# A change to a kernel

A Trainium2 kernel in raw Bass. Each change is traced through the code before it is run; then its result is given, and at the end why.

## The inputs

From the reference program:

~~~python
kernel_name = 'mk_seq_preln_d1_jaxref_r8_a8cc95'
~~~

The reference program's inputs, by name, type and shape:

~~~text
L0_attn_x: float32 [1, 2048, 256]
L0_attn_w_qkv: float32 [384, 256]
L0_attn_w_proj: float32 [256, 256]
L0_attn_q_gain: float32 [16]
L0_ffn_w_router: float32 [256, 8]
L0_ffn_w1: float32 [8, 256, 176]
L0_ffn_w2: float32 [8, 176, 256]
L0_ffn_w3: float32 [8, 256, 176]
L0_ffn_ws1: float32 [256, 352]
L0_ffn_ws2: float32 [352, 256]
L0_ffn_ws3: float32 [256, 352]
~~~

## The kernel

This version passes the check below. Parts that the changes do not touch are left out, as marked.

~~~python
from contextlib import ExitStack
import numpy as np
import concourse.bass as bass
from concourse import mybir
ALU = mybir.AluOpType
ACT = mybir.ActivationFunctionType
AX = mybir.AxisListType.X
F32 = mybir.dt.float32
F32R = mybir.dt.float32r
BF16 = mybir.dt.bfloat16
I32 = mybir.dt.int32
P = 128
T = 2048
D = 256
KD = D // P
NT = T // P
CH = 512
TPC = CH // P
NC = T // CH
NH, NKV, HD = 16, 4, 16
HPG = NH // NKV
QKV = (NH + 2 * NKV) * HD
HS = HPG + 1
SLOT = 64
PAIRS = HPG // 2
VW = 32
GROUP = 128
E, F, FS = 8, 176, 352
FH = F // 2
UP = 2 * F
SH = -(-FS // P)
FLAT = NC * SH
TILES = (2 * T - E) // P + E
NYO = 4
SPARE = TILES - 2 * T // P
ROWS = E * T + SPARE * P
PADS = 15
ID, WEIGHT = D, D + 1
ROW = D + 2
RMS_EPS = 1.1920929e-07
LN_EPS = 1e-05
SCALE = HD ** -0.5
SMALL_STEPS = 11
EXP_LOW, EXP_HIGH = -80.0, 70.0
NPB = 4
NSB = 3
LAG = 2
UNITS = [(j, kt) for j in range(NC) for kt in range(TPC * (j + 1))]
NU = len(UNITS)
LAST_OF = [max(u for u, (c, _) in enumerate(UNITS) if c == j) for j in range(NC)]
ROUNDS = NC
QKD = (HS + 1) * HD
HI, LO = 0, 1
Q_PARTS, K_PARTS = (HI, LO, HI), (HI, HI, LO)
MOVES = 2 * len(Q_PARTS) + len(K_PARTS)
K_BY_ACT = 2
# ... lines 57 to 66 left out
FIRST_GROUP = {
    7: [("round", 0, 2)], 8: [("out", 0, 0)], 12: [("out", 0, 1)], 14: [("round", 0, 3)],
    24: [("out", 0, 2)], **{30 + 2 * r: [("round", 1, r)] for r in range(ROUNDS)}, NU - 1: [("weights",)],
}
MID_GROUP = {1: [("out", 1, 3)], 4: [("out", 0, 0)], 12: [("out", 0, 1)], 24: [("out", 0, 2)], **NEXT_ROUNDS}
LAST_GROUP = {
    1: [("out", 1, 3)], 4: [("out", 0, 0)], 5: [("step", 0, 0)], 6: [("step", 1, 0)], 8: [("step", 2, 0)],
    9: [("step", 3, 0)], 12: [("out", 0, 1)], 14: [("step", 4, 0)], 15: [("step", 5, 0)], 16: [("step", 0, 1)],
    17: [("step", 1, 1)], 18: [("step", 6, 0)], 19: [("step", 2, 1)], 20: [("step", 3, 1)], 22: [("step", 7, 0)],
    24: [("out", 0, 2)], 26: [("step", 4, 1)], 27: [("step", 5, 1)], 28: [("step", 0, 2)], 29: [("step", 1, 2)],
    30: [("step", 6, 1)], 31: [("step", 2, 2)], 32: [("step", 3, 2)], 34: [("step", 7, 1)], 37: [("step", 4, 2)],
}
STEPS = 8
AFTER = {
    (0, 0): [("out", 0, 3), ("step", 5, 2)], (1, 0): [("step", 6, 2), ("step", 0, 3), ("step", 1, 3)],
    (2, 0): [("step", 2, 3)], (2, 1): [("step", 3, 3)], (3, 0): [("step", 7, 2)],
    (5, 0): [("step", 4, 3), ("step", 5, 3)], (6, 0): [("step", 6, 3)], (7, 1): [("step", 7, 3)],
# ... lines 84 to 86 left out
X_FIRST = 2
X_MID = X_FIRST + uses(FIRST_GROUP)
X_LAST = X_MID + (NKV - 2) * uses(MID_GROUP)
def round_use(g, c):
    if g == 0 and c < X_FIRST:
        return c + 1
    schedule, base = (FIRST_GROUP, X_FIRST) if g < 2 else (MID_GROUP, X_MID + (g - 2) * uses(MID_GROUP))
    before = [v for u in sorted(schedule) for v in schedule[u]]
    return base + before.index(("round", min(g, 1), c)) + 1
# ... lines 96 to 110 left out
def build(nc, x, w_qkv, w_proj, q_gain, w_router, w1, w2, w3, ws1, ws2, ws3, rope_cos, rope_sin, out):
    x_t = x.rearrange("a (t p) d -> (a p) t d", p=P)
    out_t = out.rearrange("a (t p) d -> (a p) t d", p=P)
    with ExitStack() as ctx:
        def sb(name, shape, dt, where=ctx):
            return where.enter_context(nc.sbuf_tensor(name, shape, dt))
        def sem(name):
            return ctx.enter_context(nc.semaphore(name))
# ... lines 119 to 122 left out
        before_b = sb("before_b", [P, P], BF16)
        ones_b = sb("ones_b", [P, P], BF16)
        levels = sb("levels", [P, NT], F32)
        numbers = sb("numbers", [P, TILES], F32)
        bases = sb("bases", [P, E], F32)
        wpT = sb("wpT", [P, KD, D], F32R)
        wr_f = sb("wr_f", [P, KD, E], F32)
        wr = sb("wr", [P, KD, 2, E], F32R)
        stats = sb("stats", [P, NT, 6], F32)
        y_scale = sb("y_scale", [P, NT], F32)
        sc = sb("sc", [P, 4, TPC, E], F32)
        sel_b = sb("sel_b", [P, TPC + 1, E], BF16)
        choice = sb("choice", [P, 2, TPC, E], F32)
        picked = sb("picked", [P, 2, TPC, E], F32)
        cw = sb("cw", [P, 3, TPC], F32)
        ints = sb("ints", [P, TILES], I32)
        slots = sb("slots", [P, 2, 2, TPC], I32)
        reach = sb("reach", [P, E], F32)
        tl = sb("tl", [P, 3, E], F32)
        te = sb("te", [P, 2, TILES], F32)
        tile_e = sb("tile_e", [P, TILES], I32)
        tile_r = sb("tile_r", [P, TILES], I32)
        mv = sb("mv", [P, NT, 2], F32)
        sm = sb("sm", [P, 5, NT * HS], F32)
        x_aff = sb("x_aff", [P, 2, NT], F32)
        y_sb = sb("y_sb", [P, NT, D], F32)
        v_sb = sb("v_sb", [P, NT, VW], F32)
        o_sb = sb("o_sb", [P, CH], F32)
        rec = sb("rec", [P, TPC, HPG], F32)
        attn = ExitStack()
        prob = sb("prob", [P, NPB, HPG, CH], F32, attn)
        qk = sb("qk", [P, 2, PAIRS + 1, T], F32R, attn)
        attn.close()
        w2_parts = sb("w2_parts", [P, 2, E, 2, D], F32R)
        sil = sb("sil", [P, 2, CH], F32)
        hid = sb("hid", [P, 2, CH], F32)
        hid_hi = sb("hid_hi", [P, 2, CH], F32R)
        hid_lo = sb("hid_lo", [P, 2, CH], F32R)
        tail = ExitStack()
        xs_3 = sb("xs_3", [P, 2, TPC, ROW], F32, tail)
# ... lines 163 to 168 left out
        sb("hold_xs_3", [P, 2 * TPC * ROW - 8 * P * KD], F32, last)
# ... lines 170 to 172 left out
        xs_0 = sb("xs_0", [P, 2, TPC, ROW], F32, last)
        cmp_ = sb("cmp_", [P, 2, TPC, E, E], F32, last)
        xs_1 = sb("xs_1", [P, 2, TPC, ROW], F32, last)
        last.close()
        moe = ExitStack()
        xg = sb("xg", [P, NXG, ROW], F32, moe)
# ... lines 179 to 184 left out
        sb("hold_parity", [P, (PAIRS + 1) * T], F32)
        prep = ExitStack()
        qkv = sb("qkv", [P, NT, QKV], F32, prep)
        over = ExitStack()
        x_sb = sb("x_sb", [P, NT, D], F32, over)
        over.close()
        qT = sb("qT", [P, 2, T], F32R, prep)
        wk_a = sb("wk_a", [P, NT, HS, HD], F32, prep)
        wk_b = sb("wk_b", [P, NT, HS + 1, HD], F32, prep)
        wk_c = sb("wk_c", [P, NT, HS, HD], F32, prep)
        part1 = sb("part1", [P, QKV * D // P], BF16, prep)
        part2 = sb("part2", [P, QKV * D // P + QKV * D // P // GROUP], BF16, prep)
        xT_hi = sb("xT_hi", [P, 2, KD, CH], F32R, prep)
        xT_lo = sb("xT_lo", [P, 2, KD, CH], F32R, prep)
        tern = sb("tern", [P, 2, 3, D], BF16, prep)
        wload = sb("wload", [P, 2, 3, D], F32, prep)
        wb_proj = sb("wb_proj", [P, 2 * D], BF16, prep)
        cos_sb = sb("cos_sb", [P, NT, HD], F32, prep)
        sin_sb = sb("sin_sb", [P, NT, HD], F32, prep)
        gain = sb("gain", [P, NH], F32, prep)
        shift = sb("shift", [P, NH], F32, prep)
        small_w = sb("small_w", [P, 3, NH], F32, prep)
# ... lines 207 to 214 stand in the diff
        over_x2.close()
        x2T = sb("x2T", [P, NC, 2, KD, CH], F32R)
        w13_hi = sb("w13_hi", [P, KD, E, UP], F32R)
        w13_lo = sb("w13_lo", [P, KD, E, UP], F32R)
        ws_hi = sb("ws_hi", [P, KD, 2, FS], F32R)
        ws_lo = sb("ws_lo", [P, KD, 2, FS], F32R)
        ws2_hi = sb("ws2_hi", [P, SH, D], F32R)
        ws2_lo = sb("ws2_lo", [P, SH, D], F32R)
        stage = sb("stage", [P, NST, PIECE_COLS], F32)
        x2T_hi, x2T_lo = ([x2T[:, NC - 1 - j, h] for j in range(NC)] for h in range(2))
        ps = ctx.enter_context(nc.psum_tensor("ps", [P, 8, CH], F32))
        O_BANK, X_BANK = 6, 7
        xb = ps[:, X_BANK, :].bitcast(BF16)
        ld_w = [sem("ld_w_qkv"), sem("ld_w_proj")]
        ld_x = [sem(f"ld_x{c}") for c in range(NC)]
# ... lines 230 to 233 left out
        consts = sem("consts")
# ... lines 235 to 256 left out
        ld_first_k = [sem(f"ld_first_k{c}") for c in range(K_BY_ACT)]
        x_full = sem("x_full")
        x_free = sem("x_free")
        v_ready = sem("v_ready")
        s_ready = sem("s_ready")
        exp_done = sem("exp_done")
        mask_done = sem("mask_done")
        pv_done = sem("pv_done")
        o_copied = sem("o_copied")
        piece_hi = sem("piece_hi")
        piece_done = sem("piece_done")
        yT_hi_ready = sem("yT_hi_ready")
        x2_ready = sem("x2_ready")
        x2T_hi_ready = sem("x2T_hi_ready")
        logit_ready = sem("logit_ready")
        score_ready = sem("score_ready")
# ... lines 273 to 279 stand in the diff
        sent = [sem(f"sent{j}") for j in range(NC)]
        h1_ready = sem("h1_ready")
        h3_ready = sem("h3_ready")
        sil_ready = sem("sil_ready")
        hid_ready = sem("hid_ready")
        hid_hi_ready = sem("hid_hi_ready")
        hid_lo_ready = sem("hid_lo_ready")
        down_done = sem("down_done")
        evicted = sem("evicted")
        rows_ready = sem("rows_ready")
        experts_ready = sem("experts_ready")
        ld_xg = [sem(f"ld_xg{i}") for i in range(NXG)]
        xt_psum = sem("xt_psum")
        xt_hi_ready = sem("xt_hi_ready")
        xt_lo_ready = sem("xt_lo_ready")
        up_psum = sem("up_psum")
        sil2_ready = sem("sil2_ready")
        hid2_ready = sem("hid2_ready")
        ht_psum = sem("ht_psum")
        ht_hi_ready = sem("ht_hi_ready")
        ht_lo_ready = sem("ht_lo_ready")
        y_psum = sem("y_psum")
        yl_ready = sem("yl_ready")
        yo_ready = sem("yo_ready")
        landed = [sem(f"landed{i}") for i in range(NYO)]
        ld_fin = [sem(f"ld_fin{c}") for c in range(NC)]
        fin_ready = sem("fin_ready")
        rows_d = nc.dram_tensor("rows_by_expert", (ROWS, ROW), F32, kind="Internal").ap()
        pair_d = nc.dram_tensor("pair_out", (2 * T + ROWS, D), F32, kind="Internal").ap()
        qk_f, qT_f, shT_f = (t[:].bitcast(F32) for t in (qk, qT, shT))
        def move_q(queue, g, c, hf, want, done):
            cs = slice(c * CH, (c + 1) * CH)
            for n, part in enumerate(Q_PARTS):
                if part == want:
                    queue.dma_start(qk_f[n:P:4, (g + 1) % 2, hf, cs],
                                    qT_f[2 * HD * hf:2 * HD * (hf + 1), part, cs]).then_inc(done, 16)
        def move_k(queue, g, c, want, done):
            cs = slice(c * CH, (c + 1) * CH)
            for n, part in enumerate(K_PARTS):
                if part == want:
                    queue.dma_start(qk_f[n:P:4, (g + 1) % 2, PAIRS, cs], qT_f[HPG * HD:QKD, part, cs]).then_inc(done, 16)
        def step_use(n, j):
            return X_LAST + ORDER.index(("step", n, j)) + 1
        def bank_of(use):
            after_attention = use - X_LAST - len(ORDER) + uses(AFTER)
            return O_BANK if after_attention > 1 and after_attention % 2 == 0 else X_BANK
        def line(ap):
            return ap.rearrange("p t h d -> p (t h d)")
# ... lines 328 to 332 left out
        def piece_parts(n):
            buf = stage[:, n % NST, :]
            kind, *at = PIECES[n]
            if kind == "shared":
                k, = at
                return [(buf[:, 0:2 * FS].rearrange("p (w f) -> p w f", w=2), ws_hi[:, k], ws_lo[:, k])]
            if kind == "shared down":
# ... lines 340 to 342 left out
            if kind == "up":
# ... lines 344 to 355 left out
        def _(sp):
            sp.dma_start(x_sb[:, 0:TPC, :], x_t[:, 0:TPC, :]).then_inc(ld_x[0], 16)
            sp.dma_start(wload[:, 0, :, :], w_qkv.rearrange("(r p) d -> p r d", p=P)).then_inc(ld_w[0], 16)
            for c in range(1, NC):
                sp.dma_start(x_sb[:, TPC * c:TPC * (c + 1), :], x_t[:, TPC * c:TPC * (c + 1), :]).then_inc(ld_x[c], 16)
            sp.dma_start(gain[:], q_gain.partition_broadcast(P)).then_inc(ld_small, 16)
            sp.dma_start(wr_f[:], w_router.rearrange("(k p) e -> p k e", p=P)).then_inc(ld_small, 16)
            sp.dma_start(cos_sb[:], rope_cos.rearrange("(t p) d -> p t d", p=P)).then_inc(ld_small, 16)
            sp.dma_start(sin_sb[:], rope_sin.rearrange("(t p) d -> p t d", p=P)).then_inc(ld_small, 16)
            sp.dma_start(wload[:, 1, 0:2, :], w_proj.rearrange("(r p) d -> p r d", p=P)).then_inc(ld_w[1], 16)
            def move_shifts(g):
                for hf in range(2):
                    half, row = divmod((2 * g + hf) * 2 * HD, P)
                    sp.dma_start(qk_f[3:P:4, (g + 1) % 2, hf, :].rearrange("p (a c) -> p a c", c=P),
                                 shT_f[row:row + 2 * HD, half, :].unsqueeze(1).broadcast_to([2 * HD, T // P, P])
                                 ).then_inc(ld_qk[0], 16)
            def move(g, c):
                if g == 0 and c == 0:
                    move_shifts(g)
                for want, ready, at in ((HI, hi_taken, NC * g + c + 1), (LO, x_free, round_use(g, c))):
                    sp.wait_ge(ready, at)
                    for hf in range(2):
                        move_q(sp, g, c, hf, want, ld_qk[c])
                    if g > 0 or c >= K_BY_ACT:
# ... lines 380 to 407 stand in the diff
            sp.dma_start(res[:], x_t[:, 0:TPC, :]).then_inc(ld_res, 16)
            sp.wait_ge(x_free, X_LAST)
            for c in range(NC):
                sp.wait_ge(ld_qk[c], moved(NKV - 1, c))
            for n, (kind, *at) in enumerate(PIECES):
                if n >= NST:
                    sp.wait_ge(piece_done, n - NST + 1)
                buf, done = stage[:, n % NST, :], ld_stage[n % NST]
                if kind == "shared":
                    k, = at
                    for w, src in enumerate((ws1, ws3)):
                        sp.dma_start(buf[:, w * FS:(w + 1) * FS], src[k * P:(k + 1) * P, :]).then_inc(done, 16)
                elif kind == "shared down":
                    for m in range(SH):
                        r = shared_rows(m)
                        sp.dma_start(buf[0:r, m * D:(m + 1) * D], ws2[m * P:m * P + r, :]).then_inc(done, 16)
                elif kind == "up":
                    w, k, half = at
                    sp.dma_start(buf[:, 0:E // 2 * F].rearrange("p (e f) -> p e f", f=F),
                                 (w1, w3)[w][half * E // 2:(half + 1) * E // 2, k * P:(k + 1) * P, :].rearrange(
                                     "e d f -> d e f")).then_inc(done, 16)
                else:
                    h, pair = at
                    sp.dma_start(buf[0:FH, 0:2 * D].rearrange("p (e d) -> p e d", d=D),
                                 w2[2 * pair:2 * pair + 2, h * FH:(h + 1) * FH, :].rearrange("e f d -> f e d")
                                 ).then_inc(done, 16)
                if n in RES_AFTER:
                    j = RES_AFTER[n]
                    sp.wait_ge(x_free, step_use(3, j - 1))
                    sp.dma_start(res[:], x_t[:, j * TPC:(j + 1) * TPC, :]).then_inc(ld_res, 16)
            sp.wait_ge(rows_ready, 1)
            for j in range(NC):
                sp.wait_ge(sent[j], 16 * 2 * TPC)
            for i in range(TILES):
                row = nc.sync.value_load(tile_r[0:1, i:i + 1], min_val=0, max_val=ROWS - P)
                if i >= NXG:
                    last_use = i - NXG
                    sp.wait_ge(landed[last_use % NYO], 16 * (last_use // NYO + 1))
                sp.dma_start(xg[:, i % NXG, :], rows_d[bass.ds(row, P), :]).then_inc(ld_xg[i % NXG], 16)
            for b in range(NYO):
                sp.wait_ge(landed[b], 16 * len(range(b, TILES, NYO)))
            for c in range(NC):
                for w in range(2):
                    sp.dma_start(yfin[:, c, w], pair_d[w * T + c * CH:w * T + (c + 1) * CH, :].rearrange(
                        "(t p) d -> p t d", p=P)).then_inc(ld_fin[c], 16)
            for c in range(NC):
                sp.wait_ge(fin_ready, c + 1)
                sp.dma_start(out_t[:, c * TPC:(c + 1) * TPC, :], y_sb[:, c * TPC:(c + 1) * TPC, :]).then_inc(st_out, 16)
            sp.wait_ge(st_out, 16 * NC)
        @block.gpsimd
        def _(pool):
            nc.gpsimd.memset(ident[:], 0.0).then_inc(consts, 1)
            nc.gpsimd.memset(ident_b[:], 0.0).then_inc(consts, 1)
            for t in (below, upto, before_b, ones_b):
                nc.gpsimd.memset(t[:], 1.0).then_inc(consts, 1)
            for t in (v_sb, sel_b, pads, shift_rows):
                nc.gpsimd.memset(t[:], 0.0).then_inc(consts, 1)
            pool.wait_ge(consts, 10)
            nc.gpsimd.memset(v_sb[:, :, HD:HD + 1], 1.0).then_inc(consts, 1)
            for t in (ident, ident_b):
                nc.gpsimd.affine_select(out=t[:], in_=t[:], compare_op=ALU.not_equal, fill=1.0, base=0,
                                        pattern=[[-1, P]], channel_multiplier=1).then_inc(consts, 1)
            for t, keep in ((below, ALU.is_gt), (upto, ALU.is_ge)):
                nc.gpsimd.affine_select(out=t[:], in_=t[:], compare_op=keep, fill=0.0, base=0,
                                        pattern=[[1, E], [-1, E]], channel_multiplier=0).then_inc(consts, 1)
# ... lines 473 to 479 stand in the diff
                nc.gpsimd.tensor_copy(to, ints[:, 0:n]).then_inc(consts, 1)
                pool.wait_ge(consts, numbered + 3)
                numbered += 2
            assert numbered == CONSTS - 2
            nc.gpsimd.tensor_copy(reach[:], bases[:]).then_inc(consts, 1)
            pool.wait_ge(ld_small, 64)
            steps = {"n": 0}
            def small(ins):
                steps["n"] += 1
                ins.then_inc(small_done, 1)
                pool.wait_ge(small_done, steps["n"])
            G = nc.gpsimd
            bound, minus, over = small_w[:, 0, :], small_w[:, 1, :], small_w[:, 2, :]
            small(G.tensor_scalar(bound, gain[:], float(HD), 0.0, ALU.mult, ALU.max))
            small(G.tensor_scalar(minus, gain[:], -float(HD), 0.0, ALU.mult, ALU.max))
            small(G.tensor_tensor(bound, bound, minus, ALU.add))
            small(G.tensor_scalar(over, bound, -2.0, (EXP_HIGH - EXP_LOW) / SCALE, ALU.mult, ALU.add))
            small(G.tensor_scalar(over, over, 0.0, -1.0, ALU.max, ALU.mult))
            small(G.tensor_scalar(over, over, EXP_HIGH / SCALE, 0.0, ALU.add, ALU.max))
# ... lines 499 to 507 left out
            for c in range(1, NC):
                for t in range(TPC * c, TPC * (c + 1)):
                    ins = nc.gpsimd.tensor_scalar(x_sb[:, t, :], x_sb[:, t, :], x_aff[:, 0, t:t + 1],
                                                  x_aff[:, 1, t:t + 1], ALU.mult, ALU.add)
                ins.then_inc(xn_ready, 1)
            def mask(g, u):
                pool.wait_ge(exp_done, NSB + 2 * NU * g + 2 * (u + 1))
# ... lines 515 to 517 left out
                nc.gpsimd.affine_select(out=t, in_=t, compare_op=ALU.is_ge, fill=0.0, base=0,
                                        pattern=[[0, HPG], [1, P]], channel_multiplier=-1).then_inc(mask_done, 1)
            def low_piece(n):
                pool.wait_ge(piece_hi, n + 1)
                for src, hi, lo in piece_parts(n):
                    ins = nc.gpsimd.tensor_tensor(lo, src, hi.bitcast(F32), ALU.subtract)
                ins.then_inc(piece_done, 1)
            with pool.Fori(0, NKV - 1) as g:
                for u in range(NU):
                    if on_diagonal(u):
                        mask(g, u)
            def number_rows(j):
                if j == 2:
                    pool.wait_ge(sent[0], 16 * 2 * TPC)
                if j == 0:
                    pool.wait_ge(x_full, step_use(0, 0))
                nc.gpsimd.iota(xs_of[j][:, :, :, ID].bitcast(I32), pattern=[[T, 2], [P, TPC]], base=j * CH,
                               channel_multiplier=1).then_inc(ids_ready, 1)
            def second_copy(j):
                pool.wait_ge(x2_ready, j + 1)
                nc.gpsimd.tensor_copy(xs_of[j][:, 1, :, 0:D], xs_of[j][:, 0, :, 0:D]).then_inc(copied_pool, 1)
            def send_rows(j, part):
                if part == 0:
                    pool.wait_ge(padded, 16 * (ROWS // (PADS * P)))
                    pool.wait_ge(ids_ready, j + 1)
                    if j < 2:
                        pool.wait_ge(copied_pool, j + 1)
                    else:
                        pool.wait_ge(copied_act, j - 1)
                    pool.wait_ge(slots_ready, j + 1)
                for t in range(2 * part, 2 * part + 2):
                    for w in range(2):
                        nc.gpsimd.indirect_dma_start(
                            out=rows_d, out_offset=bass.IndirectOffsetOnAxis(ap=slots[:, j % 2, w, t:t + 1], axis=0),
                            in_=xs_of[j][:, w, t, :], in_offset=None).then_inc(sent[j], 16)
            for u in range(NU):
                if on_diagonal(u):
                    mask(NKV - 1, u)
                for n in LOW_PIECES.get(u, ()):
                    if n == 5:
                        send_rows(0, 0)
                        send_rows(0, 1)
                        second_copy(1)
# ... lines 561 to 602 left out
            for i in range(TILES):
                pool.wait_ge(yo_ready, i + 1)
                nc.gpsimd.indirect_dma_start(
                    out=pair_d, out_offset=bass.IndirectOffsetOnAxis(ap=xg[:, i % NXG, ID:ID + 1].bitcast(I32), axis=0),
                    in_=yo[:, i % NYO, :], in_offset=None).then_inc(landed[i % NYO], 16)
        @block.scalar
        def _(act):
# ... lines 610 to 649 left out
            def exps(g, u):
                c0 = first_col(u)
                for hf in range(2):
                    n = 2 * u + hf
                    act.wait_ge(s_ready, 2 * NU * g + n + 1)
                    if hf == 0:
                        act.wait_ge(pv_done, NU * g + u + 1)
# ... lines 657 to 674 left out
            def steps(events):
                for kind, *args in events:
                    if kind == "step" and args[0] in (0, 1, 4, 5):
                        high_part(*args)
            for u in range(NU):
# ... lines 680 to 682 left out
            with act.Fori(1, NKV - 1) as g:
                for u in range(NU):
                    exps(g, u)
            for u in range(NU):
# ... lines 687 to 701 left out
            act.wait_ge(pv_done, NPB + NU * NKV)
# ... lines 703 to 739 left out
            for i in range(TILES + 2):
                if i < TILES:
                    tile_silu(i)
                if 1 <= i <= TILES:
                    tile_hidden_high(i - 1)
                if i + 2 < TILES:
# ... lines 746 to 749 left out
        def _(dve):
            chain = {"n": 0, "base": 0}
            def link(ins):
                chain["n"] += 1
                ins.then_inc(vseq, 1)
                dve.wait_ge(vseq, chain["base"] + chain["n"])
            def looped(turn, per_turn):
                chain["before"] = chain["base"] + chain["n"]
                chain["base"], chain["n"] = chain["before"] + turn * per_turn, 0
            def loop_ends(turns, per_turn):
                assert chain["n"] == per_turn, (chain["n"], per_turn)
                chain["base"], chain["n"] = chain["before"] + turns * per_turn, 0
            V = nc.vector
            def rsqrt(n, src, mult, eps):
                a, i, y, t = (sm[:, q, 0:n] for q in (0, 1, 3, 2))
                link(V.tensor_scalar(a, src, mult, eps, ALU.mult, ALU.add))
                link(V.tensor_single_scalar(i.bitcast(I32), a.bitcast(I32), 1, ALU.logical_shift_right))
                link(V.tensor_scalar(y.bitcast(I32), i.bitcast(I32), -1.0, float(0x5f3759df), ALU.mult, ALU.add))
                for _ in range(3):
                    link(V.tensor_tensor(t, y, y, ALU.mult))
                    link(V.scalar_tensor_tensor(t, t, -0.5, a, ALU.mult, ALU.mult))
                    link(V.scalar_tensor_tensor(y, t, 1.5, y, ALU.add, ALU.mult))
# ... lines 772 to 776 left out
            def group_scales(n, rows):
# ... lines 778 to 782 left out
                link(V.tensor_reduce(total, mag.rearrange("p (g c) -> p g c", g=gr), AX, ALU.add))
                link(V.tensor_single_scalar(scale_b, total, 1.0 / GROUP, ALU.mult))
                link(V.tensor_single_scalar(scale_b, scale_b, FLOOR, ALU.max))
                V.tensor_copy(scale_f, scale_b)
                link(V.tensor_single_scalar(low, scale_b, 257.0 / 512.0, ALU.mult))
            def ternary(n, rows):
# ... lines 789 to 794 left out
                for g in range(gr):
                    c = slice(g * GROUP, (g + 1) * GROUP)
                    ins = V.scalar_tensor_tensor(val[:, c], mag[:, c], low[:, g:g + 1], sign[:, c], ALU.is_gt, ALU.mult)
                link(ins)
                for g in range(gr):
                    c = slice(g * GROUP, (g + 1) * GROUP)
                    ins = V.scalar_tensor_tensor(diff[:, c], val[:, c], scale_f[:, g:g + 1], wb[:, c], ALU.mult,
                                                 ALU.subtract)
                link(ins)
                V.tensor_tensor(wt, wb, diff, ALU.add).then_inc(tern_ready, 1)
# ... lines 805 to 810 left out
            def affine_x(c0, c1):
# ... lines 812 to 817 left out
                ins = V.scalar_tensor_tensor(x_aff[:, 1, t0:t1], mv[:, t0:t1, 0], -1.0, rs, ALU.mult, ALU.mult)
# ... lines 819 to 833 left out
            def columns_qk(g, t0, t1):
                q = qkv[:, t0:t1, bass.ds(g * HPG * HD, HPG * HD)].rearrange("p t (h d) -> p t h d", d=HD)
                return q, qkv[:, t0:t1, bass.ds(g * HD + NH * HD, HD)]
            def squares_qk(g, t0, t1):
# ... lines 838 to 840 left out
                V.tensor_tensor(a[:, :, 0:HPG, :], q, q, ALU.mult)
                link(V.tensor_tensor(a[:, :, HPG, :], k, k, ALU.mult))
                link(V.tensor_reduce(sm[:, 4, 0:nt * HS], a.rearrange("p t h d -> p (t h) d"), AX, ALU.add))
            def scale_qk(g, t0, t1):
# ... lines 845 to 848 left out
                gq = gain[:, bass.ds(g * HPG, HPG)].unsqueeze(1).broadcast_to([P, nt, HPG])
                link(V.tensor_tensor(rs[:, :, 0:HPG], rs[:, :, 0:HPG], gq, ALU.mult))
                V.tensor_tensor(b[:, :, 0:HPG, :], q, rs[:, :, 0:HPG].unsqueeze(3).broadcast_to([P, nt, HPG, HD]),
                                ALU.mult)
                link(V.tensor_tensor(b[:, :, HPG, :], k, rs[:, :, HPG:HS].broadcast_to([P, nt, HD]), ALU.mult))
# ... lines 854 to 856 left out
            def rotate(t0, t1):
# ... lines 858 to 860 left out
                cos = cos_sb[:, t0:t1].unsqueeze(2).broadcast_to([P, nt, HS, HD])
                V.tensor_tensor(a, b[:, :, 0:HS], cos, ALU.mult)
                for to, frm in ((0, half), (half, 0)):
                    sin = sin_sb[:, t0:t1, to:to + half].unsqueeze(2).broadcast_to([P, nt, HS, half])
                    ins = V.tensor_tensor(c[:, :, :, to:to + half], b[:, :, 0:HS, frm:frm + half], sin, ALU.mult)
                link(ins)
                V.tensor_tensor(flat(b[:, :, 0:HPG]), flat(a[:, :, 0:HPG]), flat(c[:, :, 0:HPG]), ALU.add)
                twice = lambda ap: ap[:, :, HPG, :].unsqueeze(2).broadcast_to([P, nt, 2, HD])
                link(V.tensor_tensor(b[:, :, HPG:, :], twice(a), twice(c), ALU.add))
                dve.sem_inc(rot_ready, 1)
            xuse = {"base": 0, "n": 0}
            def next_use():
                xuse["n"] += 1
                dve.wait_ge(x_full, xuse["base"] + xuse["n"])
# ... lines 875 to 884 left out
            def values(g):
                dve.wait_ge(pv_done, NPB + NU * g)
                V.tensor_copy(v_sb[:, :, 0:HD], qkv[:, :, bass.ds(g * HD + (NH + NKV) * HD, HD)]
                              ).then_inc(v_ready, 1)
            def copy_output(g, j):
                dve.wait_ge(pv_done, NPB + NU * g + LAST_OF[j] + 1)
                V.tensor_copy(o_sb[:], ps[:, O_BANK, :]).then_inc(o_copied, 1)
            def take_output(g, j):
# ... lines 893 to 895 left out
                for t in range(TPC):
                    ins = V.tensor_tensor(
                        y_sb[:, TPC * j + t, bass.ds(g * HPG * HD, HPG * HD)].rearrange("p (h d) -> p h d", d=HD),
                        o[:, t, :, 0:HD], rec[:, t, :].unsqueeze(2).broadcast_to([P, HPG, HD]), ALU.mult)
# ... lines 900 to 903 left out
            dve.wait_ge(consts, CONSTS)
# ... lines 905 to 919 left out
            dve.wait_ge(qkv_ready, NT)
            values(0)
            take_round(0, 1)
            squares_qk(0, 2 * TPC, NT)
            copy_output(0, 0)
            scale_qk(0, 2 * TPC, NT)
# ... lines 926 to 928 left out
            rotate(3 * TPC, NT)
            output(0, 1)
            take_round(0, 3)
            norm_qk(1, 0, NT)
            output(0, NC - 2)
            rotate(0, NT)
# ... lines 935 to 944 left out
            with dve.Fori(1, NKV - 1) as g:
                looped(g - 1, PER_GROUP)
                xuse["base"], xuse["n"] = X_MID + (g - 1) * uses(MID_GROUP), 0
                take_output(g - 1, NC - 1)
                output(g, 0)
                norm_qk(g + 1, 0, NT)
                output(g, 1)
                rotate(0, NT)
# ... lines 953 to 959 left out
            xuse["base"], xuse["n"] = X_LAST, 0
# ... lines 961 to 977 left out
            def rms_scale(j):
                ms = sm[:, 4, 0:TPC]
                link(V.tensor_tensor(ms, mv[:, RMS, 0], mv[:, RMS, 0], ALU.mult))
                link(V.tensor_tensor(ms, ms, mv[:, RMS, 1], ALU.add))
                link(V.tensor_copy(y_scale[:, TPC * j:TPC * (j + 1)], rsqrt(TPC, ms, 1.0, RMS_EPS)))
            def next_bank():
                next_use()
                return bank_of(xuse["base"] + xuse["n"])
# ... lines 986 to 994 left out
            def add_residual(n, j):
# ... lines 996 to 999 left out
                for t in range(t0, t0 + 2):
                    ins = V.scalar_tensor_tensor(rows_of(j)[:, t, :], ps[:, bank, (t - t0) * D:(t - t0 + 1) * D],
                                                 y_scale[:, TPC * j + t:TPC * j + t + 1], res[:, t, :], ALU.mult, ALU.add)
# ... lines 1003 to 1007 left out
            def scale_x2(j):
# ... lines 1009 to 1011 left out
                for t in range(TPC):
                    ins = V.tensor_scalar(xs_of[j][:, 0, t, 0:D], rows_of(j)[:, t, :], mv[:, t, 0:1], sm[:, 3, t:t + 1],
                                          ALU.subtract, ALU.mult)
                ins.then_inc(x2_ready, 1)
            def logits(j):
                bank = next_bank()
                lg = ps[:, bank, 0:TPC * 2 * E].rearrange("p (t c e) -> p t e c", t=TPC, c=2)
                link(V.tensor_reduce(sc[:, 0], lg, AX, ALU.add))
                dve.sem_inc(x_free, 1)
                dve.sem_inc(logit_ready, 1)
            def choose(j):
                dve.wait_ge(score_ready, j + 1)
                s, rank = sc[:, 2], sc[:, 3]
                link(V.tensor_single_scalar(s, sc[:, 1], 1.0, ALU.add))
                link(V.reciprocal(s, s))
                mine = s.unsqueeze(3).broadcast_to([P, TPC, E, E])
                other = s.unsqueeze(2).broadcast_to([P, TPC, E, E])
                V.tensor_tensor(cmp_[:, 0], other, mine, ALU.is_gt)
                link(V.tensor_tensor(cmp_[:, 1], other, mine, ALU.is_equal))
                link(V.tensor_tensor(cmp_[:, 1], cmp_[:, 1], below[:].unsqueeze(1).broadcast_to([P, TPC, E, E]),
                                     ALU.mult))
                link(V.tensor_tensor(cmp_[:, 0], cmp_[:, 0], cmp_[:, 1], ALU.add))
                link(V.tensor_reduce(rank, cmp_[:, 0], AX, ALU.add))
# ... lines 1035 to 1037 left out
                link(V.tensor_tensor(picked[:], choice[:], s.unsqueeze(1).broadcast_to([P, 2, TPC, E]), ALU.mult))
                link(V.tensor_reduce(cw[:, 0:2], picked[:], AX, ALU.add))
                link(V.tensor_tensor(cw[:, 2], cw[:, 0], cw[:, 1], ALU.add))
                link(V.reciprocal(cw[:, 2], cw[:, 2]))
                link(V.tensor_tensor(xs_of[j][:, :, :, WEIGHT], cw[:, 0:2], cw[:, 2].unsqueeze(1).broadcast_to([P, 2, TPC]),
                                     ALU.mult))
            def place(j):
                bank = next_bank()
                got = ps[:, bank, 0:(TPC + 1) * E].rearrange("p (t e) -> p t e", e=E)
                at = sc[:, 3]
                link(V.tensor_tensor(at, got[:, 0:TPC], reach[:].unsqueeze(1).broadcast_to([P, TPC, E]), ALU.add))
                link(V.tensor_tensor(picked[:], choice[:], at.unsqueeze(1).broadcast_to([P, 2, TPC, E]), ALU.mult))
                if j >= 2:
                    dve.wait_ge(sent[j - 2], 16 * 2 * TPC)
                link(V.tensor_reduce(cw[:, 0:2], picked[:], AX, ALU.add))
                V.tensor_copy(slots[:, j % 2], cw[:, 0:2]).then_inc(slots_ready, 1)
                link(V.tensor_tensor(reach[:], reach[:], got[:, TPC], ALU.add))
                dve.sem_inc(x_free, 1)
            def list_tiles():
                count, tiles, back = tl[:, 0], tl[:, 1], tl[:, 2]
                wide = cmp_[:].rearrange("p a t e f -> p (a t e f)")
                over = wide[:, 0:E * NT].rearrange("p (e k) -> p e k", k=NT)
                link(V.tensor_tensor(count, reach[:], bases[:], ALU.subtract))
                link(V.tensor_tensor(over, count.unsqueeze(2).broadcast_to([P, E, NT]),
                                     levels[:].unsqueeze(1).broadcast_to([P, E, NT]), ALU.is_gt))
                link(V.tensor_reduce(tiles, over, AX, ALU.add))
                prefix = wide[:, 0:E * E].rearrange("p (e f) -> p e f", f=E)
                V.tensor_scalar(back, tiles, -float(P), float(T), ALU.mult, ALU.add)
                link(V.tensor_tensor(prefix, upto[:], tiles.unsqueeze(1).broadcast_to([P, E, E]), ALU.mult))
                link(V.tensor_reduce(count, prefix, AX, ALU.add))
                past = wide[:, 0:TILES * E].rearrange("p (i e) -> p i e", e=E)
                link(V.tensor_tensor(past, numbers[:].unsqueeze(2).broadcast_to([P, TILES, E]),
                                     count.unsqueeze(1).broadcast_to([P, TILES, E]), ALU.is_ge))
                link(V.tensor_reduce(te[:, 0], past, AX, ALU.add))
                V.tensor_single_scalar(tile_e[:], te[:, 0], float(E - 1), ALU.min).then_inc(experts_ready, 1)
                link(V.tensor_tensor(past, past, back.unsqueeze(1).broadcast_to([P, TILES, E]), ALU.mult))
                link(V.tensor_reduce(te[:, 1], past, AX, ALU.add))
                link(V.scalar_tensor_tensor(te[:, 1], numbers[:], float(P), te[:, 1], ALU.mult, ALU.add))
                V.tensor_copy(tile_r[:], te[:, 1]).then_inc(rows_ready, 1)
            def hidden(n):
                r = shared_rows(n % SH)
                dve.wait_ge(sil_ready, n + 1)
                dve.wait_ge(h3_ready, n + 1)
                if n >= 2:
                    dve.wait_ge(hid_hi_ready, n - 1)
                    dve.wait_ge(hid_lo_ready, n - 1)
                V.tensor_tensor(hid[0:r, n % 2, :], sil[0:r, n % 2, :], ps[0:r, 2 + n % 2, :], ALU.mult
                                ).then_inc(hid_ready, 1)
            def take_shared(j):
                dve.wait_ge(down_done, SH * (j + 1))
                V.tensor_tensor(rows_of(j).rearrange("p t d -> p (t d)"), ps[:, 4:6, :].rearrange("p b c -> p (b c)"),
                                rows_of(j).rearrange("p t d -> p (t d)"), ALU.add).then_inc(evicted, 1)
# ... lines 1090 to 1184 left out
            assert X_LAST + len(ORDER) == xuse["base"] + xuse["n"]
# ... lines 1186 to 1190 left out
            def tile_hidden(i):
                dve.wait_ge(sil2_ready, i + 1)
                V.scalar_tensor_tensor(hid2[:, i % 2, :], sil2[:, i % 2, :], xg[:, i % NXG, WEIGHT:WEIGHT + 1],
                                       ps[:, i % 2, F:UP], ALU.mult, ALU.mult).then_inc(hid2_ready, 1)
# ... lines 1195 to 1199 left out
            def tile_out(i):
# ... lines 1201 to 1203 left out
                V.tensor_tensor(yo[:, i % NYO, :], ps[:, 4 + i % 2, 0:D], yl[:, i % 2, :], ALU.add).then_inc(yo_ready, 1)
            tile_low(0)
            tile_low(1)
            for i in range(TILES + 2):
                if i < TILES:
# ... lines 1209 to 1211 left out
                if 1 <= i <= TILES:
                    tile_hidden_low(i - 1)
                if i + 2 < TILES:
# ... lines 1215 to 1217 left out
            for c in range(NC):
                dve.wait_ge(ld_fin[c], 32)
                for w in range(2):
                    ins = V.tensor_tensor(rows_of(c), rows_of(c), yfin[:, c, w], ALU.add)
# ... lines 1222 to 1225 left out
        def _(pe):
# ... lines 1227 to 1230 left out
            pe.wait_ge(consts, CONSTS)
# ... lines 1232 to 1263 left out
            xuse = {"base": 0, "n": 0}
            def next_use():
                pe.wait_ge(x_free, xuse["base"] + xuse["n"])
                xuse["n"] += 1
            def turn_round(c, parts):
                pe.wait_ge(rot_ready, parts)
                if isinstance(xuse["base"], int) and xuse["base"] + xuse["n"] == 0:
# ... lines 1271 to 1294 left out
            pe.wait_ge(qkv_ready, NT)
            def scores(g, u, par):
                j, kt = UNITS[u]
                c0 = first_col(u)
                for hf in range(2):
                    n = 2 * u + hf
                    prev = n - NSB if n >= NSB else [q - 2 * NU for q in range(2 * NU) if q % NSB == n][-1]
                    pe.wait_ge(exp_done, NSB + 2 * NU * g + prev + 1)
# ... lines 1303 to 1311 left out
                    ins.then_inc(s_ready, 1)
            diagonal = [u for u in range(NU) if on_diagonal(u)]
            def times_values(g, u):
# ... lines 1315 to 1322 left out
                else:
                    pe.wait_ge(exp_done, NSB + 2 * NU * g + 2 * (u + 1))
# ... lines 1325 to 1339 left out
            def step(n, j):
# ... lines 1341 to 1343 left out
                assert use == xuse["base"] + xuse["n"]
# ... lines 1345 to 1375 left out
                else:
# ... lines 1377 to 1379 left out
                    for t in range(TPC):
                        n_after = TPC - t
                        ins = M(ps[:, bank, (t + 1) * E:(TPC + 1) * E].rearrange("p (t e) -> p t e", e=E), ones_b[:],
                                sel_b[:, t, :].unsqueeze(1).broadcast_to([P, n_after, E]), start=False,
                                stop=(t == TPC - 1), skip_group_check=True)
                    ins.then_inc(x_full, 1)
            def exchange(g, schedule, q, parts_next):
                for kind, *args in schedule.get(q, ()):
                    if kind == "out":
                        turn_output(g - args[0], args[1])
                    elif kind == "round" and args[0] == 1:
                        turn_round(args[1], parts_next)
                    elif kind == "round":
                        turn_round(args[1], 1 + args[1])
                    elif kind == "weights":
# ... lines 1395 to 1397 left out
                    else:
                        step(*args)
            def attend(g, schedule, following, parts_next=None):
                for q in range(NU):
# ... lines 1402 to 1404 left out
                    elif u < NU:
                        scores(g, u, (g + 1) % 2)
                    elif following:
                        scores(g + 1, u - NU, g % 2)
# ... lines 1409 to 1418 left out
            for g in range(1, NKV - 1):
                xuse["base"], xuse["n"] = X_MID + (g - 1) * uses(MID_GROUP), 0
                attend(g, MID_GROUP, True, NC + 1 + g)
                assert xuse["n"] == uses(MID_GROUP)
            xuse["base"], xuse["n"] = X_LAST, 0
# ... lines 1424 to 1458 left out
            def after(key):
                for kind, *args in AFTER.get(key, ()):
                    if kind == "out":
                        turn_output(NKV - 1, args[1])
                    else:
                        step(*args)
            pe.wait_ge(exp_done, NSB + 2 * NU * NKV)
# ... lines 1466 to 1480 left out
            def tile_up(i, e):
                pe.wait_ge(xt_lo_ready, i + 1)
                n = 0
                for a, w in ((xt_hi, w13_hi), (xt_hi, w13_lo), (xt_lo, w13_hi)):
                    for k in range(KD):
                        ins = M(ps[:, i % 2, 0:UP], a[:, i % 2, k, :],
                                w[:, k, bass.ds(e, 1), :].rearrange("p e f -> p (e f)"), start=(n == 0),
# ... lines 1488 to 1496 left out
            def tile_down(i, e):
# ... lines 1498 to 1500 left out
                for h in range(2):
                    M(ps[:, 4 + i % 2, :], ht_hi[0:FH, i % 2, h, :],
                      w2_parts[0:FH, h, bass.ds(e, 1), :, :].rearrange("p e c d -> p (e c d)"), start=(h == 0),
                      stop=False, skip_group_check=True)
                for h in range(2):
                    ins = M(ps[:, 4 + i % 2, 0:D], ht_lo[0:FH, i % 2, h, :],
                            w2_parts[0:FH, h, bass.ds(e, 1), 0, :].rearrange("p e d -> p (e d)"), start=False,
                            stop=(h == 1), skip_group_check=True)
                ins.then_inc(y_psum, 1)
            def expert_of(i):
                return nc.tensor.value_load(tile_e[0:1, i:i + 1], min_val=0, max_val=E - 1)
# ... lines 1512 to 1517 left out
            for i in range(TILES + 2):
                if i < TILES:
                    tile_up(i, expert[i])
                if 1 <= i <= TILES:
                    tile_turn_hidden(i - 1)
                if i + 2 < TILES:
# ... lines 1524 to 1533 left out
def rope_tables():
    inv = (np.float32(1.0) / np.float32(10000.0) ** (np.arange(0, HD, 2, dtype=np.float32) / np.float32(HD)))
    angle = np.outer(np.arange(T, dtype=np.float32), inv.astype(np.float32)).astype(np.float32)
    c, s = np.cos(angle).astype(np.float32), np.sin(angle).astype(np.float32)
    return np.concatenate([c, c], 1), np.concatenate([s, -s], 1)
def kernel(**inputs):
# ... lines 1540 to 1543 left out
    def give(name, a):
        a = np.ascontiguousarray(a)
        arrays[f"in_{name}"] = a
        args[name] = nc.dram_tensor(f"in_{name}", a.shape, mybir.dt.from_np(a.dtype), kind="ExternalInput").ap()
# ... lines 1548 to 1552 left out
    args["out"] = nc.dram_tensor("out", (1, T, D), F32, kind="ExternalOutput").ap()
# ... lines 1554 to 1556 left out
~~~

## The check

Each version is built for the chip and then run in the instruction-level simulator with its race detector on. The run must end, and the outputs must be finite and agree with the reference within bounds. A version can fail by a data race, a semaphore race, a deadlock, NaN or inf, wrong values, a read of memory that it has not written, or a refusal by the build. The simulator fills memory that was never written with NaN and refuses most reads of bytes that still belong to an earlier tile. The race detector takes semaphore waits and drains, with what follows from them, as order. Queue order serves between TensorE's matmuls and transposes, except in the row-tile case below; on another engine it does not order a compute instruction's write after an earlier compute instruction's read, whatever the distance. It also counts as data races, when nothing orders them, two engines on one PSUM bank and 32-partition quadrant, reads included; two matmuls from different row tiles of one tiling mode into one bank and quadrant; and two Pool instructions in which different Q7 cores both read or both write the same 16 partitions, the cores being counted from each operand's start partition. A wait on an engine's compute instruction covers its earlier compute instructions. Most reads of SBUF or PSUM bytes last written under another tensor's name are refused, padding included.

## Change 1, to the kernel above

~~~diff
--- before.py
+++ after.py
@@ -207,8 +207,7 @@
         shift_rows = sb("shift_rows", [P, NH, HD], F32, prep)
         shT = sb("shT", [P, 2, P], F32R, prep)
         wqT = sb("wqT", [P, KD, QKV], F32R, prep)
-        pads = sb("pads", [P, 1, ROW], F32, prep)
-        pad_ids = sb("pad_ids", [P, ROWS // P, 1], I32, prep)
+        pads = sb("pads", [P, ROWS // P, 2], F32, prep)
         prep.close()
         over_x2 = ExitStack()
         yfin = sb("yfin", [P, NC, 2, TPC, D], F32, over_x2)
@@ -273,7 +272,6 @@
         sel_ready = sem("sel_ready")
         slots_ready = sem("slots_ready")
         ids_ready = sem("ids_ready")
-        zeroed = sem("zeroed")
         copied_pool = sem("copied_pool")
         copied_act = sem("copied_act")
         padded = sem("padded")
@@ -380,28 +378,23 @@
                         move_k(sp, g, c, want, ld_qk[c])
                 if g > 0 and c == 0:
                     move_shifts(g)
-            def clear_rows(b0, b1):
+            def mark_pads(b0, b1):
                 for b in range(b0, b1):
-                    sp.dma_start(rows_d[b * PADS * P:(b + 1) * PADS * P, :].rearrange("(k p) c -> p k c", p=P),
-                                 pads[:].broadcast_to([P, PADS, ROW])).then_inc(zeroed, 16)
+                    sp.dma_start(rows_d[b * PADS * P:(b + 1) * PADS * P, ID:ROW].rearrange("(k p) c -> p k c", p=P),
+                                 pads[:, b * PADS:(b + 1) * PADS, :], allow_slow_non_contiguous=True).then_inc(padded, 16)
             blocks = ROWS // (PADS * P)
             sp.wait_ge(ones_ready, 2)
             sp.wait_ge(shift_ready, 1)
             for c in range(NC):
                 move(0, c)
             sp.wait_ge(consts, CONSTS)
-            clear_rows(0, 3)
+            mark_pads(0, 3)
             for c in range(NC):
                 move(1, c)
             sp.wait_ge(s_ready, 2 * NU)
-            clear_rows(3, blocks)
+            mark_pads(3, blocks)
             for c in range(NC):
                 move(2, c)
-            sp.wait_ge(zeroed, 16 * blocks)
-            for b in range(blocks):
-                sp.dma_start(rows_d[b * PADS * P:(b + 1) * PADS * P, ID:ID + 1].rearrange("(k p) c -> p k c", p=P),
-                             pad_ids[:, b * PADS:(b + 1) * PADS, :].bitcast(F32),
-                             allow_slow_non_contiguous=True).then_inc(padded, 16)
             for c in range(NC):
                 move(3, c)
             sp.wait_ge(s_ready, 2 * NU * (NKV - 1))
@@ -473,7 +466,7 @@
             nc.gpsimd.affine_select(out=before_b[:], in_=before_b[:], compare_op=ALU.is_gt, fill=0.0, base=0,
                                     pattern=[[1, P]], channel_multiplier=-1).then_inc(consts, 1)
             numbered = 16
-            nc.gpsimd.iota(pad_ids[:, :, 0], pattern=[[P, ROWS // P]], base=2 * T, channel_multiplier=1).then_inc(consts, 1)
+            nc.gpsimd.iota(pads[:, :, 0].bitcast(I32), pattern=[[P, ROWS // P]], base=2 * T, channel_multiplier=1).then_inc(consts, 1)
             for to, n, step in ((levels[:], NT, P), (numbers[:], TILES, 1), (bases[:], E, T)):
                 nc.gpsimd.iota(ints[:, 0:n], pattern=[[step, n]], base=0, channel_multiplier=0).then_inc(consts, 1)
                 pool.wait_ge(consts, numbered + 2)
~~~

### Trace

1. The diff in order.
- `pads` goes from [P, 1, ROW] to [P, ROWS // P, 2] F32; `pad_ids` is removed.
- Semaphore `zeroed` is removed.
- `clear_rows` (whole rows of `rows_d`, from zeroed `pads`) becomes `mark_pads`, which writes columns ID:ROW only and increments `padded`.
- The SP calls change name. The `zeroed` wait and the separate id DMAs go.
- The Pool iota writes `pads[:, :, 0]` bitcast to I32.

2. Numbers. TILES = (4096 - 8)//128 + 8 = 39. SPARE = 39 - 32 = 7. ROWS = 8·2048 + 7·128 = 17280. ROWS // P = 135 and blocks = 135/15 = 9. D = 256, ID = 256, WEIGHT = 257, ROW = 258. Old `pads` plus `pad_ids` took 1032 + 540 = 1572 bytes per partition; new `pads` takes 1080. Space shrinks.

3. Who fills `pads`? `for t in (v_sb, sel_b, pads, shift_rows): nc.gpsimd.memset(t[:], 0.0)` still covers the whole tensor, so column 1 (the weight) is 0.0. The ids come from the iota with base 4096, step 128 and channel multiplier 1: partition p, block k holds 4096 + 128k + p. The last id is 4096 + 17279 = 21375, and `pair_d` has 4096 + 17280 = 21376 rows, so it is in bounds. The iota overwrites memset bytes; `pool.wait_ge(consts, 10)` stands between (2 + 4 + 4 = 10 increments). The instruction count is unchanged, so `numbered = 16` and CONSTS still agree.

4. Shapes of the DMA. Block b=0 targets `rows_d[0:1920, 256:258]` as p=128, k=15, c=2, from `pads[:, 0:15, :]`, also [128, 15, 2]. Middle b=4 uses 60:75, last b=8 uses rows 15360:17280 and 120:135. The inner run is two contiguous floats, 8 bytes. On the SBUF side dim 0 is the partition. Descriptors are 128·15/16 = 120 per engine, far under 65,535. SP waits `consts >= CONSTS` before the first, which covers memset and iota.

5. Semaphore `padded`. Calls (0,3) and (3,9) make nine DMAs, total 144. The consumer waits `pool.wait_ge(padded, 16 * (ROWS // (PADS * P)))` = 16·9 = 144. That is the full total, which no subset of the nine can reach. The printed waits on `zeroed` were only SP's, removed along with it. The count closes.

6. Does a real row race with a pad mark? `send_rows(0, 0)` waits the full 144 before the first indirect write, and later sends follow on Pool. Ids and weights of real rows then land over the marks in order.

7. Does the move of `pads` create an overlap with later tensors? From the start of `prep`, unpadded: qkv 24576, qT 16384, wk_a/b/c 16384, part1 and part2 3084, xT 16384, tern 3072, wload 6144, wb_proj 1024, tables 2048, gain/shift/small_w 320, shift_rows 1024, shT 1024, wqT 3072: `pads` starts near 94540 and ends near 95620. The overlay is x2T 32768, w13 45056, ws 11264, ws2 6144: `ws2_lo` is about 92160 to 95232 and `stage` starts near 95232. So a marking DMA's read of `pads` lies under both `ws2_lo` and `stage` slot 0.

8. Is that read ordered before those writes? SP no longer has a wait for the marking DMAs themselves. It waits `ld_qk[c]` for the later moves of group 3 before the first stage load. The Trainium skill's DMA page says completion is not FIFO per issuing engine. Old `pad_ids` (about 95572 to 96112) was under stage slot 0 with the same waits. What is new is the Pool write of `ws2_lo`: it follows `piece_hi`, hence a stage load, hence those SP waits. `PIECES` order is left out. This stays a possible race, long separated in time, and is not certain.

9. Which bytes of `rows_d` are now unwritten? Before, `pads[:].broadcast_to([P, PADS, ROW])` wrote columns 0:258 of all 17280 rows. Now only 256:258 are written everywhere. Columns 0:256 are written only by `send_rows`, with `in_=xs_of[j][:, w, t, :]`, for 2·2048 = 4096 token rows. The other 17280 - 4096 = 13184 rows have no printed writer for columns 0:256. `rows_d` is an Internal tensor created here, with no input behind it.

10. Are such rows read? `sp.dma_start(xg[:, i % NXG, :], rows_d[bass.ds(row, P), :])` loads 128 full rows, all 258 columns, for each i in 0..38. `list_tiles` gives tile i the row 128·i + the sum of `back` over passed experts, where back = 2048 - 128·tiles_e. For an expert with, say, 500 rows, tiles = 4 and the fourth tile has 128 rows from row 384 on, of which 12 are padding. For i past the real total, row = 8·2048 + 128·(i - total), the spare area from 16384, where all 128 rows are padding.

11. Can all 39 tiles be full of real rows? 39·128 = 4992 rows are loaded and only 4096 token rows exist, so at least 896 loaded rows are pads, whatever the router chooses. The read of unwritten columns is certain on every schedule.

12. Does the zero weight hide it? `tile_hidden` computes `(sil2 * xg[WEIGHT]) * ps`. For a pad row the up projection contracts over columns 0:256 of the row, which are NaN fill. SiLU of NaN and NaN times 0.0 are NaN. The marks therefore clean neither `ps`, `sil2`, `hid2` nor `yo`.

13. Does the NaN stay in pad rows? The final rows go to `pair_d` at ids 4096 and above, and `yfin` reads only rows 0 to 4095, so a row-isolated NaN would miss `out`. However, `xg` must be turned for `xt_hi` and `hid2` for `ht_hi`. The turning lines are left out. If they are products with the identity, 0·NaN in the contraction over tokens would poison real tokens of the tile. Even with isolated rows, the up projection and `hid2` carry NaN, which counts as NaN on the way.

14. Weighing. The possible race of step 8 is uncertain. The loss of the zero fill is certain: the first tile with padding, at the latest one of the spare tiles, brings never-written DRAM contents into `xg`. Since DRAM that nothing wrote holds NaN and a DMA copies it, the expected symptom is NaN met in the tile computation, with a refusal of the unwritten read itself as the alternative naming. The forecast is failure by NaN.

Verdict before the run: it produces NaN or inf (chance of passing: 5 in 100).

### Result

The version produced NaN or inf.

~~~text
NonfiniteError: rows_by_expert has 29440 nan elements, 89.14728682170544%
~~~

## Why change 1 failed

Another version passed the same check. Against the failing version (the hunks that bear on the fault; one other is left out):

~~~diff
--- before.py
+++ after.py
@@ -33,8 +33,9 @@
 TILES = (2 * T - E) // P + E
 NYO = 4
 SPARE = TILES - 2 * T // P
-ROWS = E * T + SPARE * P
-PADS = 15
+SEG = T + P
+ROWS = E * SEG + SPARE * P
+PADS = E + SPARE
 ID, WEIGHT = D, D + 1
 ROW = D + 2
 RMS_EPS = 1.1920929e-07
@@ -138,6 +139,7 @@
         ints = sb("ints", [P, TILES], I32)
         slots = sb("slots", [P, 2, 2, TPC], I32)
         reach = sb("reach", [P, E], F32)
+        ends = sb("ends", [P, E], I32)
         tl = sb("tl", [P, 3, E], F32)
         te = sb("te", [P, 2, TILES], F32)
         tile_e = sb("tile_e", [P, TILES], I32)
@@ -207,7 +209,8 @@
         shift_rows = sb("shift_rows", [P, NH, HD], F32, prep)
         shT = sb("shT", [P, 2, P], F32R, prep)
         wqT = sb("wqT", [P, KD, QKV], F32R, prep)
-        pads = sb("pads", [P, ROWS // P, 2], F32, prep)
+        pads = sb("pads", [P, 1, ROW], F32, prep)
+        pad_ids = sb("pad_ids", [P, PADS, 1], I32, prep)
         prep.close()
         over_x2 = ExitStack()
         yfin = sb("yfin", [P, NC, 2, TPC, D], F32, over_x2)
@@ -272,6 +275,7 @@
         sel_ready = sem("sel_ready")
         slots_ready = sem("slots_ready")
         ids_ready = sem("ids_ready")
+        zeroed = sem("zeroed")
         copied_pool = sem("copied_pool")
         copied_act = sem("copied_act")
         padded = sem("padded")
@@ -284,6 +288,7 @@
         hid_lo_ready = sem("hid_lo_ready")
         down_done = sem("down_done")
         evicted = sem("evicted")
+        ends_ready = sem("ends_ready")
         rows_ready = sem("rows_ready")
         experts_ready = sem("experts_ready")
         ld_xg = [sem(f"ld_xg{i}") for i in range(NXG)]
@@ -303,7 +308,8 @@
         ld_fin = [sem(f"ld_fin{c}") for c in range(NC)]
         fin_ready = sem("fin_ready")
         rows_d = nc.dram_tensor("rows_by_expert", (ROWS, ROW), F32, kind="Internal").ap()
-        pair_d = nc.dram_tensor("pair_out", (2 * T + ROWS, D), F32, kind="Internal").ap()
+        pads_d = nc.dram_tensor("pad_rows", (PADS * P, ROW), F32, kind="Internal").ap()
+        pair_d = nc.dram_tensor("pair_out", (2 * T + PADS * P, D), F32, kind="Internal").ap()
         qk_f, qT_f, shT_f = (t[:].bitcast(F32) for t in (qk, qT, shT))
         def move_q(queue, g, c, hf, want, done):
             cs = slice(c * CH, (c + 1) * CH)
@@ -378,23 +384,21 @@
                         move_k(sp, g, c, want, ld_qk[c])
                 if g > 0 and c == 0:
                     move_shifts(g)
-            def mark_pads(b0, b1):
-                for b in range(b0, b1):
-                    sp.dma_start(rows_d[b * PADS * P:(b + 1) * PADS * P, ID:ROW].rearrange("(k p) c -> p k c", p=P),
-                                 pads[:, b * PADS:(b + 1) * PADS, :], allow_slow_non_contiguous=True).then_inc(padded, 16)
-            blocks = ROWS // (PADS * P)
             sp.wait_ge(ones_ready, 2)
             sp.wait_ge(shift_ready, 1)
             for c in range(NC):
                 move(0, c)
             sp.wait_ge(consts, CONSTS)
-            mark_pads(0, 3)
+            sp.dma_start(pads_d.rearrange("(k p) c -> p k c", p=P), pads[:].broadcast_to([P, PADS, ROW])).then_inc(zeroed, 16)
             for c in range(NC):
                 move(1, c)
-            sp.wait_ge(s_ready, 2 * NU)
-            mark_pads(3, blocks)
+            sp.wait_ge(zeroed, 16)
+            sp.dma_start(pads_d[:, ID:ID + 1].rearrange("(k p) c -> p k c", p=P), pad_ids[:].bitcast(F32),
+                         allow_slow_non_contiguous=True).then_inc(padded, 16)
             for c in range(NC):
                 move(2, c)
+            sp.wait_ge(padded, 16)
+            sp.dma_start(rows_d[E * SEG:ROWS, :], pads_d[E * P:PADS * P, :]).then_inc(padded, 16)
             for c in range(NC):
                 move(3, c)
             sp.wait_ge(s_ready, 2 * NU * (NKV - 1))
@@ -428,7 +432,12 @@
                     j = RES_AFTER[n]
                     sp.wait_ge(x_free, step_use(3, j - 1))
                     sp.dma_start(res[:], x_t[:, j * TPC:(j + 1) * TPC, :]).then_inc(ld_res, 16)
+            sp.wait_ge(ends_ready, 1)
+            for e in range(E):
+                end = nc.sync.value_load(ends[0:1, e:e + 1], min_val=e * SEG, max_val=e * SEG + T)
+                sp.dma_start(rows_d[bass.ds(end, P), :], pads_d[e * P:(e + 1) * P, :]).then_inc(padded, 16)
             sp.wait_ge(rows_ready, 1)
+            sp.wait_ge(padded, 16 * (2 + E))
             for j in range(NC):
                 sp.wait_ge(sent[j], 16 * 2 * TPC)
             for i in range(TILES):
@@ -466,8 +475,8 @@
             nc.gpsimd.affine_select(out=before_b[:], in_=before_b[:], compare_op=ALU.is_gt, fill=0.0, base=0,
                                     pattern=[[1, P]], channel_multiplier=-1).then_inc(consts, 1)
             numbered = 16
-            nc.gpsimd.iota(pads[:, :, 0].bitcast(I32), pattern=[[P, ROWS // P]], base=2 * T, channel_multiplier=1).then_inc(consts, 1)
-            for to, n, step in ((levels[:], NT, P), (numbers[:], TILES, 1), (bases[:], E, T)):
+            nc.gpsimd.iota(pad_ids[:, :, 0], pattern=[[P, PADS]], base=2 * T, channel_multiplier=1).then_inc(consts, 1)
+            for to, n, step in ((levels[:], NT, P), (numbers[:], TILES, 1), (bases[:], E, SEG)):
                 nc.gpsimd.iota(ints[:, 0:n], pattern=[[step, n]], base=0, channel_multiplier=0).then_inc(consts, 1)
                 pool.wait_ge(consts, numbered + 2)
                 nc.gpsimd.tensor_copy(to, ints[:, 0:n]).then_inc(consts, 1)
@@ -1050,12 +1058,13 @@
                 count, tiles, back = tl[:, 0], tl[:, 1], tl[:, 2]
                 wide = cmp_[:].rearrange("p a t e f -> p (a t e f)")
                 over = wide[:, 0:E * NT].rearrange("p (e k) -> p e k", k=NT)
+                V.tensor_copy(ends[:], reach[:]).then_inc(ends_ready, 1)
                 link(V.tensor_tensor(count, reach[:], bases[:], ALU.subtract))
                 link(V.tensor_tensor(over, count.unsqueeze(2).broadcast_to([P, E, NT]),
                                      levels[:].unsqueeze(1).broadcast_to([P, E, NT]), ALU.is_gt))
                 link(V.tensor_reduce(tiles, over, AX, ALU.add))
                 prefix = wide[:, 0:E * E].rearrange("p (e f) -> p e f", f=E)
-                V.tensor_scalar(back, tiles, -float(P), float(T), ALU.mult, ALU.add)
+                V.tensor_scalar(back, tiles, -float(P), float(SEG), ALU.mult, ALU.add)
                 link(V.tensor_tensor(prefix, upto[:], tiles.unsqueeze(1).broadcast_to([P, E, E]), ALU.mult))
                 link(V.tensor_reduce(count, prefix, AX, ALU.add))
                 past = wide[:, 0:TILES * E].rearrange("p (i e) -> p i e", e=E)
~~~

`mark_pads` writes only `rows_d[..., ID:ROW]`. The removed `clear_rows` wrote all 258 columns of all 17280 rows. Columns 0:256 are now written only by `send_rows`, for 4096 rows, yet `xg[:, i % NXG, :]` loads 128 full rows per tile.

The message fits one such load. 128·258 = 33024 elements, and 29440/33024 = 89.147 %. Since 29440 = 115·256, the tile likely held 13 token rows and 115 pad rows with NaN data and finite id and weight. The rule, from the statement of the check, is that never-written memory is NaN; the message shows that the finite test fails on `rows_by_expert`.

The repair builds zeroed full rows in `pads_d` and gives them ids. It copies 128 rows behind each expert's end (`rows_d[bass.ds(end, P), :]`) and 896 rows from `E * SEG`. `SEG = T + P` makes room, `back` follows it, and `padded` must reach 16·(2 + 8) = 160 before the loads. Every loaded row is written, so this cures the fault.

On a chip (not run) those columns hold stale bits. Pad results go to ids from 4096, which `yfin` never reads. Harm depends on whether the left-out turning lines mix rows, so it is unclear.

The trace in hindsight. The forecast was right. Steps 9 to 11 decided it: 17280 − 4096 = 13184 rows lack data columns, and 39·128 − 4096 = 896 loaded rows are pads at least.

Step 14 is false in "the expected symptom is NaN met in the tile computation": the message names `rows_by_expert`, so NaN is met in the DRAM rows themselves. The other numbers recount correctly.

Step 8's possible race was not reported, though the run got past the stage loads to a load of `xg`. The passing version lacks it: SP waits `zeroed` at 16 and `padded` at 16, which covers the reads of `pads` and `pad_ids`. Step 13's identity products are a guess over left-out lines. The result settles step 14's doubt between NaN and a refused read.

To carry over. When a change narrows a DMA that clears a DRAM scratch tensor to a few columns, list every column that later loads read and check that each loaded row, padding included, still has a writer.
